# Shared three-slot PSUM ring for transposes, gram matrices and first layer; 40-row gram matmuls; field extension and row scaling moved to the Vector engine

A Trainium2 kernel in raw Bass, reviewed for correctness before it was run.

## The reference

~~~python
import numpy as np
import jax
import jax.numpy as jnp
def _softmax(x, axis=-1):
    return jax.nn.softmax(x, axis=axis)
def _gelu(x):
    return jax.nn.gelu(x, approximate=True)
def _silu(x):
    return jax.nn.silu(x)
def _sigmoid(x):
    return jax.nn.sigmoid(x)
def _layernorm(x, axis=-1, eps=1e-05):
    m = jnp.mean(x, axis=axis, keepdims=True)
    v = jnp.var(x, axis=axis, keepdims=True)
    return (x - m) / jnp.sqrt(v + eps)
def _scatter_add(tgt, idx, src, axis=0):
    return tgt.at[idx].add(src)
def _segment_sum(src, seg, n):
    return jax.ops.segment_sum(src, seg, n)
kernel_name = 'mk_rec_standalone_d1_rec_r8_0680d7'
def setup_inputs(seed: int=0):
    np.random.seed(seed)
    _w = jnp.asarray
    def _rec_inputs():
        import jax
        import jax.numpy as jnp
        _rk = jax.random.key(seed)
        r_x = -0.000154849 + 1.00019 * jax.random.normal(jax.random.fold_in(_rk, 1), (2048, 40, 64), jnp.float32)
        return r_x
    r_x = _rec_inputs()
    def _L0_rec_setup():
        import jax, jax.numpy as jnp
        import numpy as np
        N_FEATURE = 40
        EMBED_DIM = 64
        HIDDEN = 64
        OUT_DIM = 1
        BATCH = 256
        _ROW, _COL = np.triu_indices(N_FEATURE, k=1)
        ROW = jnp.asarray(_ROW)
        COL = jnp.asarray(_COL)
        key = jax.random.key(seed)
        ks = jax.random.split(key, 7)
        s_e = 1.0 / np.sqrt(EMBED_DIM)
        s_h = 1.0 / np.sqrt(HIDDEN)
        return {'x': jax.random.normal(ks[0], (BATCH, N_FEATURE, EMBED_DIM), jnp.float32), 'W1': jax.random.uniform(ks[1], (HIDDEN, EMBED_DIM), jnp.float32, -s_e, s_e), 'b1': jax.random.uniform(ks[2], (HIDDEN,), jnp.float32, -s_e, s_e), 'W2': jax.random.uniform(ks[3], (1, HIDDEN), jnp.float32, -s_h, s_h), 'b2': jax.random.uniform(ks[4], (1,), jnp.float32, -s_h, s_h), 'Wl': jax.random.uniform(ks[5], (OUT_DIM, EMBED_DIM), jnp.float32, -s_e, s_e), 'bl': jax.random.uniform(ks[6], (OUT_DIM,), jnp.float32, -s_e, s_e)}
    _L0_rec_all = _L0_rec_setup()
    _L0_rec_in = {k: v for k, v in _L0_rec_all.items() if k in ('W1', 'b1', 'W2', 'b2', 'Wl', 'bl')}
    del _L0_rec_all
    return {'r_x': r_x, 'L0_rec_W1': _L0_rec_in['W1'], 'L0_rec_b1': _L0_rec_in['b1'], 'L0_rec_W2': _L0_rec_in['W2'], 'L0_rec_b2': _L0_rec_in['b2'], 'L0_rec_Wl': _L0_rec_in['Wl'], 'L0_rec_bl': _L0_rec_in['bl']}
def reference(r_x, L0_rec_W1, L0_rec_b1, L0_rec_W2, L0_rec_b2, L0_rec_Wl, L0_rec_bl):
    import jax
    import jax.numpy as jnp
    def _L0_rec_ref(x, W1, b1, W2, b2, Wl, bl):
        import jax, jax.numpy as jnp
        import numpy as np
        N_FEATURE = 40
        EMBED_DIM = 64
        HIDDEN = 64
        OUT_DIM = 1
        BATCH = 256
        _ROW, _COL = np.triu_indices(N_FEATURE, k=1)
        ROW = jnp.asarray(_ROW)
        COL = jnp.asarray(_COL)
        p = x[:, ROW, :]
        q = x[:, COL, :]
        inner = p * q
        h = jax.nn.relu(jnp.einsum('bpe,he->bph', inner, W1) + b1)
        logits = jnp.einsum('bph,oh->bpo', h, W2) + b2
        attn = jax.nn.softmax(logits, axis=1)
        pooled = jnp.sum(inner * attn, axis=1)
        return pooled @ Wl.T + bl
    y = _L0_rec_ref(r_x, L0_rec_W1, L0_rec_b1, L0_rec_W2, L0_rec_b2, L0_rec_Wl, L0_rec_bl)
    return y
_drawn_inputs = setup_inputs
def setup_inputs(seed=0):
    import zlib
    import numpy as np
    out = dict(_drawn_inputs(seed))
    spreads = {}
    factors = {}
    for name, (base, spread) in spreads.items():
        noise = np.random.default_rng([zlib.crc32(name.encode()), seed]).standard_normal(out[name].shape)
        drawn = base * np.exp(spread * noise) if base else spread * noise
        out[name] = jnp.asarray(drawn.astype(out[name].dtype))
    for name, factor in factors.items():
        out[name] = (out[name] * factor).astype(out[name].dtype)
    return out
~~~

## The kernel before

This version passed the check below.

~~~python
from contextlib import ExitStack
import concourse.bass as bass
from concourse import mybir
F32 = mybir.dt.float32
ALU = mybir.AluOpType
ACT = mybir.ActivationFunctionType
AX_X = mybir.AxisListType.X
P = 128
def window_view(tile, offset, dims, rows=slice(0, P)):
    whole = tile[rows, :]
    return bass.AP(whole.tensor, whole.offset + offset, [list(whole.ap[0])] + dims)
def pair_attention_kernel(nc, x, w1, b1, w2, b2, wl, bl, y):
    BATCH, FIELDS, EMBED = x.shape
    HIDDEN = w1.shape[0]
    assert EMBED == HIDDEN == P // 2
    DUOS = BATCH // 2
    SHIFTS = FIELDS // 2 - 1
    SPAN = FIELDS // 2
    LAST = SPAN // 2
    HALF = SHIFTS * SPAN + LAST
    PAIRS = 2 * HALF
    EXT = FIELDS + SPAN
    STEP_DUOS = 2
    STEP = STEP_DUOS * PAIRS
    STEPS = DUOS // STEP_DUOS
    CHUNK_STEPS = 8
    CHUNK_DUOS = CHUNK_STEPS * STEP_DUOS
    CHUNKS = STEPS // CHUNK_STEPS
    ROUND_STEPS = 32
    ROUND_DUOS = ROUND_STEPS * STEP_DUOS
    ROUNDS = STEPS // ROUND_STEPS
    CHUNKS_PER_ROUND = ROUND_STEPS // CHUNK_STEPS
    TT = CHUNK_DUOS * FIELDS // P
    U = FIELDS // TT
    RING = 4
    INNER_RING = 8
    BANK = 512
    QUAD = 32
    TILE = P // 2
    GRAM_STORES = 8
    GRAM_PAIRS = CHUNK_DUOS // 2
    GRAM_END = GRAM_PAIRS * FIELDS
    assert P * TT == CHUNK_DUOS * FIELDS and U * TT == FIELDS and SPAN % TT == 0
    assert GRAM_END <= BANK and SPAN <= QUAD and ROUND_STEPS == QUAD
    with ExitStack() as ctx:
        def sb(name, shape, dt=F32):
            return ctx.enter_context(nc.sbuf_tensor(name, shape, dt))
        def pb(name, shape):
            return ctx.enter_context(nc.psum_tensor(name, shape, F32))
        def sem(name):
            return ctx.enter_context(nc.semaphore(name))
        ident = sb("ident", [P, P])
        w1_rows = sb("w1_rows", [P, P])
        w1_block = sb("w1_block", [P, P])
        w2_window = sb("w2_window", [P, 2 * QUAD - 1])
        wl_col = sb("wl_col", [P, 1])
        b1_col = sb("b1_col", [P, 1])
        b2_col = sb("b2_col", [P, 1])
        bl_col = sb("bl_col", [P, 1])
        x_rows = [sb(f"x_rows{s}", [P, TT, 2, EMBED]) for s in range(2)]
        xt = [sb(f"xt{s}", [P, CHUNK_DUOS * EXT]) for s in range(2)]
        inner = sb("inner", [P, INNER_RING * STEP])
        x_scaled = sb("x_scaled", [P, CHUNK_DUOS * FIELDS])
        gram_rows = [sb(f"gram_rows{s}", [P, 2, GRAM_PAIRS, FIELDS]) for s in range(2)]
        gram = sb("gram", [P, STEP_DUOS * SPAN * FIELDS])
        hidden = [sb(f"hidden{s}", [P, STEP]) for s in range(RING)]
        logits = sb("logits", [P, PAIRS])
        weight = sb("weight", [P, PAIRS])
        weighted = sb("weighted", [P, HALF])
        row_max = sb("row_max", [P, STEP_DUOS])
        exp_bias = sb("exp_bias", [P, STEP_DUOS])
        round_stats = sb("round_stats", [P, 4 * STEP_DUOS])
        stats = sb("stats", [P, 4 * STEP_DUOS, ROUNDS])
        maxima = sb("maxima", [ROUNDS, STEP_DUOS, 2, P // 2])
        top = sb("top", [ROUNDS, STEP_DUOS, P // 2])
        down = sb("down", [ROUNDS, STEP_DUOS, 2, P // 2])
        scale = sb("scale", [ROUNDS, STEP_DUOS * P])
        part = sb("part", [ROUNDS, 3, STEP_DUOS * P])
        total = sb("total", [ROUNDS, 3, P])
        weighted_sum = sb("weighted_sum", [ROUNDS, P])
        inverse = sb("inverse", [ROUNDS, P])
        ratio = sb("ratio", [ROUNDS, P])
        y_out = sb("y_out", [ROUNDS, P])
        h_bank = [pb(f"h_bank{n}", [P, 2 * BANK]) for n in range(2)]
        logit_bank = pb("logit_bank", [P, STEP_DUOS * BANK])
        turn_bank = pb("turn_bank", [P, 2 * BANK])
        zeroed = sem("zeroed")
        ident_ready = sem("ident_ready")
        w1_loaded = sem("w1_loaded")
        wl_loaded = sem("wl_loaded")
        b1_loaded = sem("b1_loaded")
        w2_loaded = sem("w2_loaded")
        offsets_loaded = sem("offsets_loaded")
        w1_turned = sem("w1_turned")
        w1_ready = sem("w1_ready")
        x_loaded = [sem(f"x_loaded{s}") for s in range(2)]
        turned = sem("turned")
        xt_ready = sem("xt_ready")
        scaled_ready = sem("scaled_ready")
        gram_ready = sem("gram_ready")
        gram_copied = sem("gram_copied")
        gram_stored = [sem(f"gram_stored{s}") for s in range(2)]
        gram_loaded = sem("gram_loaded")
        inner_ready = sem("inner_ready")
        h_ready = sem("h_ready")
        hidden_ready = sem("hidden_ready")
        steps_scored = sem("steps_scored")
        logits_kept = sem("logits_kept")
        max_ready = sem("max_ready")
        dve_chain = sem("dve_chain")
        bias_ready = sem("bias_ready")
        exp_done = sem("exp_done")
        sums_done = sem("sums_done")
        stats_kept = sem("stats_kept")
        stats_turned = sem("stats_turned")
        down_ready = sem("down_ready")
        scale_ready = sem("scale_ready")
        y_ready = sem("y_ready")
        y_stored = sem("y_stored")
        gram_dram = nc.dram_tensor("gram_dram", (ROUNDS, STEP_DUOS, 2, 2, ROUND_STEPS, SPAN, FIELDS), F32,
                                   kind="Internal").ap()
        def inner_to(s):
            return 5 * (s // 2 + 1)
        TURN_AT = 0
        TURN_COPY_AT = [0, 1, 2]
        GRAM_AT = 4
        GRAM_COPY_AT = 5
        KEEP_AT = 7
        EXP_AT = [4, 5]
        SUMS_AT = [13, 14]
        x_chunks = x.rearrange("(h c b) f e -> h c (b f e)", h=2, b=CHUNK_DUOS).rearrange(
            "h c (p t e) -> h c p t e", p=P, t=TT)
        y_dram = y.rearrange("(a r k) o -> r a (k o)", a=2, k=ROUND_DUOS)
        block = ctx.enter_context(nc.Block())
        @block.sync
        def _(sp):
            def load_chunk(n):
                for half in range(2):
                    sp.dma_start(x_rows[n % 2][:, :, half, :], x_chunks[half, n]).then_inc(x_loaded[n % 2], 16)
            def store_gram(n):
                sp.wait_ge(gram_copied, n + 1)
                r, k = n // CHUNKS_PER_ROUND, n % CHUNKS_PER_ROUND * CHUNK_STEPS
                for j in range(STEP_DUOS):
                    for half in range(2):
                        of = (2 * j + half) * QUAD
                        for ab in range(2):
                            sp.dma_start(
                                gram_dram[r, j, half, ab, k:k + CHUNK_STEPS].rearrange("k i n -> i k n"),
                                gram_rows[n % 2][of:of + SPAN, ab, :, :]).then_inc(gram_stored[n % 2], 16)
            def load_gram(r):
                for parity in range(2):
                    sp.wait_ge(gram_stored[parity], 16 * GRAM_STORES * CHUNKS_PER_ROUND // 2 * (r + 1))
                if r:
                    sp.wait_ge(stats_kept, r)
                for j in range(STEP_DUOS):
                    sp.dma_start(gram[:, j * SPAN * FIELDS:(j + 1) * SPAN * FIELDS],
                                 gram_dram[r, j].rearrange("h a k i n -> (h a k) (i n)")).then_inc(gram_loaded, 16)
            halves = [slice(half * HIDDEN, (half + 1) * HIDDEN) for half in range(2)]
            load_chunk(0)
            sp.wait_ge(zeroed, 1)
            for rows in halves:
                sp.dma_start(w1_rows[rows, rows], w1).then_inc(w1_loaded, 16)
            for rows in halves:
                sp.dma_start(wl_col[rows, :], wl.rearrange("o e -> e o")).then_inc(wl_loaded, 16)
            for rows in halves:
                sp.dma_start(b1_col[rows, :], b1.rearrange("(h o) -> h o", o=1)).then_inc(b1_loaded, 16)
            sp.wait_ge(zeroed, 2)
            for rows in halves:
                sp.dma_start(w2_window[rows, QUAD - 1:QUAD], w2.rearrange("o h -> h o")).then_inc(w2_loaded, 16)
            load_chunk(1)
            for column, value in ((b2_col, b2), (bl_col, bl)):
                sp.dma_start(column[:, :], value.rearrange("(h o) -> h o", o=1).to_broadcast([P, 1])).then_inc(
                    offsets_loaded, 16)
            for n in range(CHUNKS):
                if n + 2 < CHUNKS:
                    sp.wait_ge(turned, n + 1)
                    load_chunk(n + 2)
                store_gram(n)
                if n % CHUNKS_PER_ROUND == CHUNKS_PER_ROUND - 1:
                    load_gram(n // CHUNKS_PER_ROUND)
            sp.wait_ge(y_ready, 1)
            sp.dma_start(y_dram, y_out[:, :].rearrange("r (a k) -> r a k", a=2)).then_inc(y_stored, 16)
            sp.wait_ge(y_stored, 16)
        @block.gpsimd
        def _(pool):
            nc.gpsimd.memset(ident[:, :], 0.0).then_inc(ident_ready, 1)
            pool.wait_ge(ident_ready, 1)
            nc.gpsimd.affine_select(out=ident[:, :], in_=ident[:, :], compare_op=ALU.not_equal, fill=1.0,
                                    base=0, pattern=[[-1, P]], channel_multiplier=1).then_inc(ident_ready, 1)
        @block.tensor
        def _(pe):
            def turn_chunk(n):
                pe.wait_ge(x_loaded[n % 2], 32 * (n // 2 + 1))
                if n:
                    pe.wait_ge(gram_copied, n)
                for t in range(TT):
                    last = nc.tensor.transpose(turn_bank[:, t * P:(t + 1) * P],
                                               x_rows[n % 2][:, t, :, :].rearrange("p h e -> p (h e)"), ident[:, :])
                last.then_inc(turned, 1)
            def gram_matrix(n):
                pe.wait_ge(scaled_ready, n + 1)
                for m in range(GRAM_PAIRS):
                    for j in range(2):
                        duo = 2 * m + j
                        for half in range(2):
                            g = 2 * j + half
                            scaled_at = duo * FIELDS + half * SPAN
                            fields_at = duo * EXT + half * SPAN
                            for ab in range(2):
                                rows = slice(ab * EMBED, (ab + 1) * EMBED)
                                at = ab * BANK + m * FIELDS
                                last = nc.tensor.matmul(
                                    turn_bank[g * QUAD:g * QUAD + SPAN, at:at + FIELDS],
                                    x_scaled[rows, scaled_at:scaled_at + SPAN],
                                    xt[n % 2][rows, fields_at:fields_at + FIELDS], start=True, stop=True,
                                    tile_position=(ab * TILE, g * QUAD))
                last.then_inc(gram_ready, 1)
            def hidden_layer(s):
                for half in range(2):
                    if half == 0:
                        pe.wait_ge(inner_ready, inner_to(s))
                    if s:
                        pe.wait_ge(hidden_ready, 2 * s + half - 1)
                    for j in range(STEP_DUOS):
                        at = (s % INNER_RING) * STEP + j * PAIRS + half * HALF
                        for part in range(2):
                            to = j * TILE + part * QUAD
                            for ab in range(2):
                                rows = slice(ab * EMBED, (ab + 1) * EMBED)
                                of = ab * EMBED + part * QUAD
                                last = nc.tensor.matmul(
                                    h_bank[half][to:to + QUAD, ab * BANK:ab * BANK + HALF],
                                    w1_block[rows, of:of + QUAD], inner[rows, at:at + HALF], start=True, stop=True,
                                    tile_position=(ab * TILE, to))
                    last.then_inc(h_ready, 1)
            def score(s):
                pe.wait_ge(hidden_ready, 2 * (s + 1))
                if s == 0:
                    pe.wait_ge(w2_loaded, 2 * 16)
                k = s % ROUND_STEPS
                if k == 0 and s:
                    pe.wait_ge(logits_kept, s // ROUND_STEPS)
                first = ROUND_STEPS - 1 - k
                for half in range(2):
                    for ab in range(2):
                        g = 2 * half + ab
                        at = half * PAIRS + ab * HALF
                        for j in range(STEP_DUOS):
                            rows = slice(j * TILE, (j + 1) * TILE)
                            last = nc.tensor.matmul(
                                logit_bank[g * QUAD:(g + 1) * QUAD, j * BANK:j * BANK + HALF],
                                w2_window[rows, first:first + QUAD], hidden[s % RING][rows, at:at + HALF],
                                start=(k == 0), stop=(k == ROUND_STEPS - 1), tile_position=(j * TILE, g * QUAD))
                last.then_inc(steps_scored, 1)
            pe.wait_ge(ident_ready, 2)
            pe.wait_ge(zeroed, 3)
            turn_chunk(0)
            pe.wait_ge(w1_loaded, 2 * 16)
            nc.tensor.transpose(h_bank[0][:, 0:P], w1_rows[:, :], ident[:, :]).then_inc(w1_turned, 1)
            pe.wait_ge(w1_ready, 1)
            for s in range(STEPS):
                n, at = s // CHUNK_STEPS, s % CHUNK_STEPS
                hidden_layer(s)
                if s:
                    score(s - 1)
                else:
                    gram_matrix(0)
                late = n == 0
                if n + 1 < CHUNKS and at == GRAM_AT + late:
                    gram_matrix(n + 1)
                if n + 1 < CHUNKS and at == TURN_AT + late:
                    turn_chunk(n + 1)
            score(STEPS - 1)
            pe.wait_ge(stats_kept, ROUNDS)
            for n in range(4 * STEP_DUOS):
                last = nc.tensor.transpose(turn_bank[0:ROUNDS, n * P:(n + 1) * P], stats[:, n, :], ident[:, :])
            last.then_inc(stats_turned, 1)
        @block.scalar
        def _(act):
            def copy_turned(n, part):
                if part == 0:
                    act.wait_ge(turned, n + 1)
                    if n >= 2:
                        act.wait_ge(inner_ready, inner_to((n - 1) * CHUNK_STEPS - 1))
                        act.wait_ge(gram_ready, n - 1)
                if part < 2:
                    fields, at = ((FIELDS, 0), (SPAN, FIELDS))[part]
                    u = fields // TT
                    nc.scalar.copy(window_view(xt[n % 2], at, [[EXT, CHUNK_DUOS], [TT, u], [1, TT]]),
                                   window_view(turn_bank, 0, [[U, CHUNK_DUOS], [1, u], [P, TT]])).then_inc(xt_ready, 1)
                else:
                    if n == 0:
                        act.wait_ge(wl_loaded, 2 * 16)
                    else:
                        act.wait_ge(gram_ready, n)
                    nc.scalar.activation(
                        window_view(x_scaled, 0, [[FIELDS, CHUNK_DUOS], [TT, U], [1, TT]]),
                        window_view(turn_bank, 0, [[U, CHUNK_DUOS], [1, U], [P, TT]]),
                        ACT.Copy, scale=wl_col[:, 0:1]).then_inc(scaled_ready, 1)
            def copy_gram(n):
                act.wait_ge(gram_ready, n + 1)
                if n >= 2:
                    act.wait_ge(gram_stored[n % 2], 16 * GRAM_STORES * (n // 2))
                nc.scalar.copy(gram_rows[n % 2][:, :, :, :].rearrange("p a m n -> p a (m n)"),
                               turn_bank[:, :].rearrange("p (a n) -> p a n", a=2)[:, :, 0:GRAM_END]).then_inc(
                                   gram_copied, 1)
            def relu(s, half):
                if half == 0 and s >= RING:
                    act.wait_ge(steps_scored, s - RING + 1)
                act.wait_ge(h_ready, 2 * s + half + 1)
                nc.scalar.activation(
                    hidden[s % RING][:, half * PAIRS:(half + 1) * PAIRS].rearrange("p (a n) -> p a n", a=2),
                    h_bank[half][:, :].rearrange("p (a n) -> p a n", a=2)[:, :, 0:HALF],
                    ACT.Relu, bias=b1_col[:, 0:1]).then_inc(hidden_ready, 1)
            def exp_of_round(r, j):
                if j == 0:
                    act.wait_ge(bias_ready, r + 1)
                nc.scalar.activation(weight[:, j * HALF:(j + 1) * HALF], logits[:, j * HALF:(j + 1) * HALF], ACT.Exp,
                                     bias=exp_bias[:, j:j + 1],
                                     accum_out=round_stats[:, STEP_DUOS + j:STEP_DUOS + j + 1]).then_inc(exp_done, 1)
            for part in range(2):
                copy_turned(0, part)
            act.wait_ge(w1_turned, 1)
            nc.scalar.copy(w1_block[:, :], h_bank[0][:, 0:P]).then_inc(w1_ready, 1)
            copy_turned(0, 2)
            act.wait_ge(b1_loaded, 2 * 16)
            for s in range(STEPS):
                n, at = s // CHUNK_STEPS, s % CHUNK_STEPS
                for half in range(2):
                    relu(s, half)
                if s == 0:
                    copy_gram(0)
                for j in range(STEP_DUOS):
                    r, after = (s - EXP_AT[j]) // ROUND_STEPS, (s - EXP_AT[j]) % ROUND_STEPS
                    if r > 0 and after == 0:
                        exp_of_round(r - 1, j)
                late = n == 0
                if n + 1 < CHUNKS:
                    if at == GRAM_COPY_AT + late:
                        copy_gram(n + 1)
                    for part in range(3):
                        if at == TURN_COPY_AT[part] + late:
                            copy_turned(n + 1, part)
            for j in range(STEP_DUOS):
                exp_of_round(ROUNDS - 1, j)
            act.wait_ge(down_ready, 1)
            nc.scalar.activation(scale[:, :], down[:, :, :, :].rearrange("r j h s -> r (j h s)"), ACT.Exp).then_inc(
                scale_ready, 1)
        @block.vector
        def _(dve):
            def products(s):
                n, in_chunk = s // CHUNK_STEPS, s % CHUNK_STEPS
                if in_chunk == 0:
                    dve.wait_ge(xt_ready, 2 * (n + 1))
                if s >= INNER_RING:
                    dve.wait_ge(h_ready, (s - INNER_RING + 1) * 2)
                fields = xt[n % 2]
                to = (s % INNER_RING) * STEP
                at = in_chunk * STEP_DUOS * EXT
                for half in range(2):
                    nc.vector.tensor_tensor(
                        window_view(inner, to + half * HALF, [[PAIRS, STEP_DUOS], [SPAN, SHIFTS], [1, SPAN]]),
                        window_view(fields, at + half * SPAN, [[EXT, STEP_DUOS], [0, SHIFTS], [1, SPAN]]),
                        window_view(fields, at + half * SPAN + 1, [[EXT, STEP_DUOS], [1, SHIFTS], [1, SPAN]]),
                        ALU.mult).then_inc(inner_ready, 1)
                if s % 2:
                    to, at, duos = to - STEP, at - STEP_DUOS * EXT, 2 * STEP_DUOS
                    nc.vector.tensor_tensor(
                        window_view(inner, to + SHIFTS * SPAN, [[PAIRS, duos], [HALF, 2], [1, LAST]]),
                        window_view(fields, at, [[EXT, duos], [SPAN + LAST, 2], [1, LAST]]),
                        window_view(fields, at + SPAN, [[EXT, duos], [SPAN + LAST, 2], [1, LAST]]),
                        ALU.mult).then_inc(inner_ready, 1)
            def softmax_of_round(r):
                dve.wait_ge(steps_scored, (r + 1) * ROUND_STEPS)
                if r:
                    dve.wait_ge(exp_done, 2 * r)
                nc.vector.tensor_copy(logits[:, :].rearrange("p (j n) -> p j n", j=STEP_DUOS),
                                      logit_bank[:, :].rearrange("p (j n) -> p j n", j=STEP_DUOS)[:, :, 0:HALF]).then_inc(
                                          logits_kept, 1)
                dve.wait_ge(logits_kept, r + 1)
                nc.vector.reduce_max(row_max[:, :], logits[:, :].rearrange("p (j n) -> p j n", j=STEP_DUOS),
                                     AX_X).then_inc(max_ready, 1)
                if r == 0:
                    dve.wait_ge(offsets_loaded, 2 * 16)
                dve.wait_ge(max_ready, r + 1)
                nc.vector.tensor_scalar(round_stats[:, 0:STEP_DUOS], row_max[:, :], b2_col[:, 0:1], None,
                                        ALU.add).then_inc(dve_chain, 1)
                dve.wait_ge(dve_chain, r + 1)
                nc.vector.tensor_scalar(exp_bias[:, :], round_stats[:, 0:STEP_DUOS], -1.0, b2_col[:, 0:1],
                                        ALU.mult, ALU.add).then_inc(bias_ready, 1)
            def sums_of_round(r, j):
                dve.wait_ge(exp_done, 2 * r + j + 1)
                if j == 0:
                    dve.wait_ge(gram_loaded, 32 * (r + 1))
                main, of, gram_at = SHIFTS * SPAN, j * HALF, j * SPAN * FIELDS
                nc.vector.tensor_tensor_reduce(
                    out=weighted[:, 0:main].rearrange("p (d i) -> p d i", i=SPAN),
                    in0=weight[:, of:of + main].rearrange("p (d i) -> p d i", i=SPAN),
                    in1=window_view(gram, gram_at + 1, [[1, SHIFTS], [FIELDS + 1, SPAN]]),
                    scale=1.0, scalar=0.0, op0=ALU.mult, op1=ALU.add,
                    accum_out=round_stats[:, 4 + j:5 + j]).then_inc(sums_done, 1)
                for half in range(2):
                    rows = slice(half * P // 2, (half + 1) * P // 2)
                    nc.vector.tensor_tensor_reduce(
                        out=weighted[rows, main:HALF], in0=weight[rows, of + main:of + HALF],
                        in1=window_view(gram, gram_at + SPAN + half * LAST * (FIELDS + 1), [[FIELDS + 1, LAST]], rows),
                        scale=1.0, scalar=0.0, op0=ALU.mult, op1=ALU.add,
                        accum_out=round_stats[rows, 6 + j:7 + j]).then_inc(sums_done, 1)
                if j == STEP_DUOS - 1:
                    dve.wait_ge(sums_done, 6 * (r + 1))
                    nc.vector.tensor_copy(stats[:, :, r:r + 1],
                                          round_stats[:, :].rearrange("p (n o) -> p n o", o=1)).then_inc(stats_kept, 1)
                else:
                    dve.wait_ge(sums_done, 6 * r + 3)
            dve.memset(w1_rows[:, :], 0.0).then_inc(zeroed, 1)
            dve.memset(w2_window[:, :], 0.0).then_inc(zeroed, 1)
            dve.memset(turn_bank[:, TT * P:2 * BANK], 0.0).then_inc(zeroed, 1)
            for s in range(STEPS):
                products(s)
                r, after = s // ROUND_STEPS - 1, s % ROUND_STEPS
                if r >= 0:
                    if after == KEEP_AT:
                        softmax_of_round(r)
                    for j in range(STEP_DUOS):
                        if after == SUMS_AT[j]:
                            sums_of_round(r, j)
            softmax_of_round(ROUNDS - 1)
            for j in range(STEP_DUOS):
                sums_of_round(ROUNDS - 1, j)
            dve.wait_ge(stats_turned, 1)
            rounds = slice(0, ROUNDS)
            maximum = turn_bank[rounds, 0:2 * P].rearrange("r (j h s) -> r j h s", j=STEP_DUOS, h=2)
            sums = turn_bank[rounds, 2 * P:8 * P].rearrange("r (n q) -> r n q", n=3)
            chained = [ROUNDS]
            def chain(instruction):
                chained[0] += 1
                instruction.then_inc(dve_chain, 1)
                dve.wait_ge(dve_chain, chained[0])
            chain(nc.vector.tensor_copy(maxima[:, :, :, :], maximum))
            chain(nc.vector.tensor_tensor(top[:, :, :], maxima[:, :, 0, :], maxima[:, :, 1, :], ALU.max))
            nc.vector.tensor_tensor(down[:, :, :, :], maxima[:, :, :, :],
                                    window_view(top, 0, [[P // 2, STEP_DUOS], [0, 2], [1, P // 2]], rounds),
                                    ALU.subtract).then_inc(down_ready, 1)
            dve.wait_ge(scale_ready, 1)
            chain(nc.vector.tensor_tensor(part[:, :, :], sums,
                                          window_view(scale, 0, [[0, 3], [1, STEP_DUOS * P]], rounds), ALU.mult))
            parts = part[:, :, :].rearrange("r n (j h s) -> r (n j) h s", j=STEP_DUOS, h=2)
            chain(nc.vector.tensor_tensor(total[:, :, :].rearrange("r n (j s) -> r (n j) s", j=STEP_DUOS),
                                          parts[:, :, 0, :], parts[:, :, 1, :], ALU.add))
            chain(nc.vector.tensor_tensor(weighted_sum[:, :], total[:, 1, :], total[:, 2, :], ALU.add))
            chain(nc.vector.reciprocal(inverse[:, :], total[:, 0, :]))
            chain(nc.vector.tensor_tensor(ratio[:, :], weighted_sum[:, :], inverse[:, :], ALU.mult))
            nc.vector.tensor_scalar(y_out[:, :].rearrange("r (a k j) -> r j a k", a=2, j=STEP_DUOS),
                                    ratio[:, :].rearrange("r (j a k) -> r j a k", j=STEP_DUOS, a=2),
                                    bl_col[rounds, 0:1], None, ALU.add).then_inc(y_ready, 1)
_INS = ['r_x', 'L0_rec_W1', 'L0_rec_b1', 'L0_rec_W2', 'L0_rec_b2', 'L0_rec_Wl', 'L0_rec_bl']
def kernel(**inputs):
    import numpy as np
    import concourse.bacc as bacc
    from concourse.bass_utils import run_bass_kernel_spmd
    nc = bacc.Bacc("TRN2", target_bir_lowering=False, num_devices=1)
    arrays, args = {}, []
    for name in _INS:
        a = np.ascontiguousarray(inputs[name])
        arrays[f"in_{name}"] = a
        args.append(nc.dram_tensor(f"in_{name}", a.shape, mybir.dt.from_np(a.dtype), kind="ExternalInput").ap())
    y = nc.dram_tensor("out_y", (inputs['r_x'].shape[0], 1), F32, kind="ExternalOutput").ap()
    pair_attention_kernel(nc, *args, y)
    return run_bass_kernel_spmd(nc, [arrays], core_ids=[0]).results[0]["out_y"]
~~~

## The change

The change replaces the dedicated hidden-layer and transpose PSUM banks with one ring of three two-bank slots. The Tensor engine fills the slots in a fixed order and the Scalar engine empties them in the same order, counted by `slots_filled` and `slots_emptied`. The gram matrix of each duo becomes one 40x40 product per batch half, and the wrapped field order is restored by the stores to DRAM. A third `xt` buffer and earlier transposes give more lead time, and the Vector engine now writes the extended fields and the scaled rows, which takes two copies per chunk off the Scalar engine.

~~~diff
--- before.py
+++ after.py
@@ -33,16 +33,18 @@
     TT = CHUNK_DUOS * FIELDS // P
     U = FIELDS // TT
     RING = 4
     INNER_RING = 8
+    XT_RING = 3
+    SLOTS = 3
     BANK = 512
     QUAD = 32
     TILE = P // 2
-    GRAM_STORES = 8
+    GRAM_STORES = 12
     GRAM_PAIRS = CHUNK_DUOS // 2
     GRAM_END = GRAM_PAIRS * FIELDS
     assert P * TT == CHUNK_DUOS * FIELDS and U * TT == FIELDS and SPAN % TT == 0
-    assert GRAM_END <= BANK and SPAN <= QUAD and ROUND_STEPS == QUAD
+    assert GRAM_END <= BANK and FIELDS <= TILE and TT * P <= 2 * BANK and ROUND_STEPS == QUAD
     with ExitStack() as ctx:
         def sb(name, shape, dt=F32):
             return ctx.enter_context(nc.sbuf_tensor(name, shape, dt))
         def pb(name, shape):
@@ -57,9 +59,9 @@
         b1_col = sb("b1_col", [P, 1])
         b2_col = sb("b2_col", [P, 1])
         bl_col = sb("bl_col", [P, 1])
         x_rows = [sb(f"x_rows{s}", [P, TT, 2, EMBED]) for s in range(2)]
-        xt = [sb(f"xt{s}", [P, CHUNK_DUOS * EXT]) for s in range(2)]
+        xt = [sb(f"xt{s}", [P, CHUNK_DUOS * EXT]) for s in range(XT_RING)]
         inner = sb("inner", [P, INNER_RING * STEP])
         x_scaled = sb("x_scaled", [P, CHUNK_DUOS * FIELDS])
         gram_rows = [sb(f"gram_rows{s}", [P, 2, GRAM_PAIRS, FIELDS]) for s in range(2)]
         gram = sb("gram", [P, STEP_DUOS * SPAN * FIELDS])
@@ -80,31 +82,25 @@
         weighted_sum = sb("weighted_sum", [ROUNDS, P])
         inverse = sb("inverse", [ROUNDS, P])
         ratio = sb("ratio", [ROUNDS, P])
         y_out = sb("y_out", [ROUNDS, P])
-        h_bank = [pb(f"h_bank{n}", [P, 2 * BANK]) for n in range(2)]
+        slot = [pb(f"slot{n}", [P, 2 * BANK]) for n in range(SLOTS)]
         logit_bank = pb("logit_bank", [P, STEP_DUOS * BANK])
-        turn_bank = pb("turn_bank", [P, 2 * BANK])
         zeroed = sem("zeroed")
         ident_ready = sem("ident_ready")
         w1_loaded = sem("w1_loaded")
         wl_loaded = sem("wl_loaded")
         b1_loaded = sem("b1_loaded")
         w2_loaded = sem("w2_loaded")
         offsets_loaded = sem("offsets_loaded")
-        w1_turned = sem("w1_turned")
-        w1_ready = sem("w1_ready")
         x_loaded = [sem(f"x_loaded{s}") for s in range(2)]
-        turned = sem("turned")
+        slots_filled = sem("slots_filled")
+        slots_emptied = sem("slots_emptied")
         xt_ready = sem("xt_ready")
         scaled_ready = sem("scaled_ready")
-        gram_ready = sem("gram_ready")
-        gram_copied = sem("gram_copied")
         gram_stored = [sem(f"gram_stored{s}") for s in range(2)]
         gram_loaded = sem("gram_loaded")
         inner_ready = sem("inner_ready")
-        h_ready = sem("h_ready")
-        hidden_ready = sem("hidden_ready")
         steps_scored = sem("steps_scored")
         logits_kept = sem("logits_kept")
         max_ready = sem("max_ready")
         dve_chain = sem("dve_chain")
@@ -120,12 +116,26 @@
         gram_dram = nc.dram_tensor("gram_dram", (ROUNDS, STEP_DUOS, 2, 2, ROUND_STEPS, SPAN, FIELDS), F32,
                                    kind="Internal").ap()
         def inner_to(s):
             return 5 * (s // 2 + 1)
-        TURN_AT = 0
-        TURN_COPY_AT = [0, 1, 2]
-        GRAM_AT = 4
-        GRAM_COPY_AT = 5
+        TURN_AT = -12
+        GRAM_AT = -7
+        SPREAD_AT = -3
+        gram_after = {max(n * CHUNK_STEPS + GRAM_AT, 1 + n): n for n in range(CHUNKS)}
+        turn_after = {n * CHUNK_STEPS + TURN_AT: n for n in range(2, CHUNKS)}
+        spread_after = {max(n * CHUNK_STEPS + SPREAD_AT, 1 + n): n for n in range(1, CHUNKS)}
+        place = {("turn", 0): 0, ("weights", 0): 1, ("turn", 1): 2}
+        for s in range(STEPS):
+            place["layer", s, 0] = len(place)
+            place["layer", s, 1] = len(place)
+            if s in gram_after:
+                place["gram", gram_after[s]] = len(place)
+            if s in turn_after:
+                place["turn", turn_after[s]] = len(place)
+        def count_to(*what):
+            return place[what] + 1
+        def banks_of(*what):
+            return slot[place[what] % SLOTS]
         KEEP_AT = 7
         EXP_AT = [4, 5]
         SUMS_AT = [13, 14]
         x_chunks = x.rearrange("(h c b) f e -> h c (b f e)", h=2, b=CHUNK_DUOS).rearrange(
@@ -137,17 +147,20 @@
             def load_chunk(n):
                 for half in range(2):
                     sp.dma_start(x_rows[n % 2][:, :, half, :], x_chunks[half, n]).then_inc(x_loaded[n % 2], 16)
             def store_gram(n):
-                sp.wait_ge(gram_copied, n + 1)
+                sp.wait_ge(slots_emptied, count_to("gram", n))
                 r, k = n // CHUNKS_PER_ROUND, n % CHUNKS_PER_ROUND * CHUNK_STEPS
                 for j in range(STEP_DUOS):
                     for half in range(2):
-                        of = (2 * j + half) * QUAD
-                        for ab in range(2):
-                            sp.dma_start(
-                                gram_dram[r, j, half, ab, k:k + CHUNK_STEPS].rearrange("k i n -> i k n"),
-                                gram_rows[n % 2][of:of + SPAN, ab, :, :]).then_inc(gram_stored[n % 2], 16)
+                        of = j * TILE + half * SPAN
+                        for to, at, count in ((0, 0, FIELDS),) if half == 0 else ((0, SPAN, SPAN), (SPAN, 0, SPAN)):
+                            for ab in range(2):
+                                sp.dma_start(
+                                    gram_dram[r, j, half, ab, k:k + CHUNK_STEPS, :, to:to + count].rearrange(
+                                        "k i n -> i k n"),
+                                    gram_rows[n % 2][of:of + SPAN, ab, :, at:at + count]).then_inc(
+                                        gram_stored[n % 2], 16)
             def load_gram(r):
                 for parity in range(2):
                     sp.wait_ge(gram_stored[parity], 16 * GRAM_STORES * CHUNKS_PER_ROUND // 2 * (r + 1))
                 if r:
@@ -172,9 +185,9 @@
                 sp.dma_start(column[:, :], value.rearrange("(h o) -> h o", o=1).to_broadcast([P, 1])).then_inc(
                     offsets_loaded, 16)
             for n in range(CHUNKS):
                 if n + 2 < CHUNKS:
-                    sp.wait_ge(turned, n + 1)
+                    sp.wait_ge(slots_filled, count_to("turn", n))
                     load_chunk(n + 2)
                 store_gram(n)
                 if n % CHUNKS_PER_ROUND == CHUNKS_PER_ROUND - 1:
                     load_gram(n // CHUNKS_PER_ROUND)
@@ -188,54 +201,52 @@
             nc.gpsimd.affine_select(out=ident[:, :], in_=ident[:, :], compare_op=ALU.not_equal, fill=1.0,
                                     base=0, pattern=[[-1, P]], channel_multiplier=1).then_inc(ident_ready, 1)
         @block.tensor
         def _(pe):
+            def wait_for_slot(*what):
+                if place[what] >= SLOTS:
+                    pe.wait_ge(slots_emptied, place[what] - SLOTS + 1)
             def turn_chunk(n):
                 pe.wait_ge(x_loaded[n % 2], 32 * (n // 2 + 1))
-                if n:
-                    pe.wait_ge(gram_copied, n)
+                wait_for_slot("turn", n)
                 for t in range(TT):
-                    last = nc.tensor.transpose(turn_bank[:, t * P:(t + 1) * P],
+                    last = nc.tensor.transpose(banks_of("turn", n)[:, t * P:(t + 1) * P],
                                                x_rows[n % 2][:, t, :, :].rearrange("p h e -> p (h e)"), ident[:, :])
-                last.then_inc(turned, 1)
+                last.then_inc(slots_filled, 1)
             def gram_matrix(n):
                 pe.wait_ge(scaled_ready, n + 1)
+                wait_for_slot("gram", n)
                 for m in range(GRAM_PAIRS):
                     for j in range(2):
                         duo = 2 * m + j
-                        for half in range(2):
-                            g = 2 * j + half
-                            scaled_at = duo * FIELDS + half * SPAN
-                            fields_at = duo * EXT + half * SPAN
-                            for ab in range(2):
-                                rows = slice(ab * EMBED, (ab + 1) * EMBED)
-                                at = ab * BANK + m * FIELDS
-                                last = nc.tensor.matmul(
-                                    turn_bank[g * QUAD:g * QUAD + SPAN, at:at + FIELDS],
-                                    x_scaled[rows, scaled_at:scaled_at + SPAN],
-                                    xt[n % 2][rows, fields_at:fields_at + FIELDS], start=True, stop=True,
-                                    tile_position=(ab * TILE, g * QUAD))
-                last.then_inc(gram_ready, 1)
-            def hidden_layer(s):
-                for half in range(2):
-                    if half == 0:
-                        pe.wait_ge(inner_ready, inner_to(s))
-                    if s:
-                        pe.wait_ge(hidden_ready, 2 * s + half - 1)
-                    for j in range(STEP_DUOS):
-                        at = (s % INNER_RING) * STEP + j * PAIRS + half * HALF
-                        for part in range(2):
-                            to = j * TILE + part * QUAD
-                            for ab in range(2):
-                                rows = slice(ab * EMBED, (ab + 1) * EMBED)
-                                of = ab * EMBED + part * QUAD
-                                last = nc.tensor.matmul(
-                                    h_bank[half][to:to + QUAD, ab * BANK:ab * BANK + HALF],
-                                    w1_block[rows, of:of + QUAD], inner[rows, at:at + HALF], start=True, stop=True,
-                                    tile_position=(ab * TILE, to))
-                    last.then_inc(h_ready, 1)
+                        for ab in range(2):
+                            rows = slice(ab * EMBED, (ab + 1) * EMBED)
+                            at = ab * BANK + m * FIELDS
+                            last = nc.tensor.matmul(
+                                banks_of("gram", n)[j * TILE:j * TILE + FIELDS, at:at + FIELDS],
+                                x_scaled[rows, duo * FIELDS:(duo + 1) * FIELDS],
+                                xt[n % XT_RING][rows, duo * EXT:duo * EXT + FIELDS], start=True, stop=True,
+                                tile_position=(ab * TILE, j * TILE))
+                last.then_inc(slots_filled, 1)
+            def first_layer(s, half):
+                if half == 0:
+                    pe.wait_ge(inner_ready, inner_to(s))
+                wait_for_slot("layer", s, half)
+                banks = banks_of("layer", s, half)
+                for j in range(STEP_DUOS):
+                    at = (s % INNER_RING) * STEP + j * PAIRS + half * HALF
+                    for part in range(2):
+                        to = j * TILE + part * QUAD
+                        for ab in range(2):
+                            rows = slice(ab * EMBED, (ab + 1) * EMBED)
+                            of = ab * EMBED + part * QUAD
+                            last = nc.tensor.matmul(
+                                banks[to:to + QUAD, ab * BANK:ab * BANK + HALF],
+                                w1_block[rows, of:of + QUAD], inner[rows, at:at + HALF], start=True, stop=True,
+                                tile_position=(ab * TILE, to))
+                last.then_inc(slots_filled, 1)
             def score(s):
-                pe.wait_ge(hidden_ready, 2 * (s + 1))
+                pe.wait_ge(slots_emptied, count_to("layer", s, 1))
                 if s == 0:
                     pe.wait_ge(w2_loaded, 2 * 16)
                 k = s % ROUND_STEPS
                 if k == 0 and s:
@@ -252,110 +263,101 @@
                                 w2_window[rows, first:first + QUAD], hidden[s % RING][rows, at:at + HALF],
                                 start=(k == 0), stop=(k == ROUND_STEPS - 1), tile_position=(j * TILE, g * QUAD))
                 last.then_inc(steps_scored, 1)
             pe.wait_ge(ident_ready, 2)
-            pe.wait_ge(zeroed, 3)
             turn_chunk(0)
             pe.wait_ge(w1_loaded, 2 * 16)
-            nc.tensor.transpose(h_bank[0][:, 0:P], w1_rows[:, :], ident[:, :]).then_inc(w1_turned, 1)
-            pe.wait_ge(w1_ready, 1)
+            nc.tensor.transpose(banks_of("weights", 0)[:, 0:P], w1_rows[:, :], ident[:, :]).then_inc(slots_filled, 1)
+            turn_chunk(1)
+            pe.wait_ge(slots_emptied, count_to("weights", 0))
             for s in range(STEPS):
-                n, at = s // CHUNK_STEPS, s % CHUNK_STEPS
-                hidden_layer(s)
+                first_layer(s, 0)
+                first_layer(s, 1)
                 if s:
                     score(s - 1)
-                else:
-                    gram_matrix(0)
-                late = n == 0
-                if n + 1 < CHUNKS and at == GRAM_AT + late:
-                    gram_matrix(n + 1)
-                if n + 1 < CHUNKS and at == TURN_AT + late:
-                    turn_chunk(n + 1)
+                if s in gram_after:
+                    gram_matrix(gram_after[s])
+                if s in turn_after:
+                    turn_chunk(turn_after[s])
             score(STEPS - 1)
             pe.wait_ge(stats_kept, ROUNDS)
+            pe.wait_ge(slots_emptied, len(place))
             for n in range(4 * STEP_DUOS):
-                last = nc.tensor.transpose(turn_bank[0:ROUNDS, n * P:(n + 1) * P], stats[:, n, :], ident[:, :])
+                last = nc.tensor.transpose(slot[0][0:ROUNDS, n * P:(n + 1) * P], stats[:, n, :], ident[:, :])
             last.then_inc(stats_turned, 1)
         @block.scalar
         def _(act):
-            def copy_turned(n, part):
-                if part == 0:
-                    act.wait_ge(turned, n + 1)
-                    if n >= 2:
-                        act.wait_ge(inner_ready, inner_to((n - 1) * CHUNK_STEPS - 1))
-                        act.wait_ge(gram_ready, n - 1)
-                if part < 2:
-                    fields, at = ((FIELDS, 0), (SPAN, FIELDS))[part]
-                    u = fields // TT
-                    nc.scalar.copy(window_view(xt[n % 2], at, [[EXT, CHUNK_DUOS], [TT, u], [1, TT]]),
-                                   window_view(turn_bank, 0, [[U, CHUNK_DUOS], [1, u], [P, TT]])).then_inc(xt_ready, 1)
-                else:
-                    if n == 0:
-                        act.wait_ge(wl_loaded, 2 * 16)
-                    else:
-                        act.wait_ge(gram_ready, n)
-                    nc.scalar.activation(
-                        window_view(x_scaled, 0, [[FIELDS, CHUNK_DUOS], [TT, U], [1, TT]]),
-                        window_view(turn_bank, 0, [[U, CHUNK_DUOS], [1, U], [P, TT]]),
-                        ACT.Copy, scale=wl_col[:, 0:1]).then_inc(scaled_ready, 1)
+            def copy_turned(n):
+                act.wait_ge(slots_filled, count_to("turn", n))
+                if n >= XT_RING:
+                    act.wait_ge(inner_ready, inner_to((n - XT_RING + 1) * CHUNK_STEPS - 1))
+                    act.wait_ge(slots_filled, count_to("gram", n - XT_RING))
+                nc.scalar.copy(window_view(xt[n % XT_RING], 0, [[EXT, CHUNK_DUOS], [TT, U], [1, TT]]),
+                               window_view(banks_of("turn", n), 0, [[U, CHUNK_DUOS], [1, U], [P, TT]])).then_inc(
+                                   slots_emptied, 1)
             def copy_gram(n):
-                act.wait_ge(gram_ready, n + 1)
+                act.wait_ge(slots_filled, count_to("gram", n))
                 if n >= 2:
                     act.wait_ge(gram_stored[n % 2], 16 * GRAM_STORES * (n // 2))
                 nc.scalar.copy(gram_rows[n % 2][:, :, :, :].rearrange("p a m n -> p a (m n)"),
-                               turn_bank[:, :].rearrange("p (a n) -> p a n", a=2)[:, :, 0:GRAM_END]).then_inc(
-                                   gram_copied, 1)
+                               banks_of("gram", n)[:, :].rearrange("p (a n) -> p a n", a=2)[:, :, 0:GRAM_END]).then_inc(
+                                   slots_emptied, 1)
             def relu(s, half):
                 if half == 0 and s >= RING:
                     act.wait_ge(steps_scored, s - RING + 1)
-                act.wait_ge(h_ready, 2 * s + half + 1)
+                act.wait_ge(slots_filled, count_to("layer", s, half))
                 nc.scalar.activation(
                     hidden[s % RING][:, half * PAIRS:(half + 1) * PAIRS].rearrange("p (a n) -> p a n", a=2),
-                    h_bank[half][:, :].rearrange("p (a n) -> p a n", a=2)[:, :, 0:HALF],
-                    ACT.Relu, bias=b1_col[:, 0:1]).then_inc(hidden_ready, 1)
+                    banks_of("layer", s, half)[:, :].rearrange("p (a n) -> p a n", a=2)[:, :, 0:HALF],
+                    ACT.Relu, bias=b1_col[:, 0:1]).then_inc(slots_emptied, 1)
             def exp_of_round(r, j):
                 if j == 0:
                     act.wait_ge(bias_ready, r + 1)
                 nc.scalar.activation(weight[:, j * HALF:(j + 1) * HALF], logits[:, j * HALF:(j + 1) * HALF], ACT.Exp,
                                      bias=exp_bias[:, j:j + 1],
                                      accum_out=round_stats[:, STEP_DUOS + j:STEP_DUOS + j + 1]).then_inc(exp_done, 1)
-            for part in range(2):
-                copy_turned(0, part)
-            act.wait_ge(w1_turned, 1)
-            nc.scalar.copy(w1_block[:, :], h_bank[0][:, 0:P]).then_inc(w1_ready, 1)
-            copy_turned(0, 2)
+            copy_turned(0)
+            act.wait_ge(slots_filled, count_to("weights", 0))
+            nc.scalar.copy(w1_block[:, :], banks_of("weights", 0)[:, 0:P]).then_inc(slots_emptied, 1)
+            copy_turned(1)
             act.wait_ge(b1_loaded, 2 * 16)
             for s in range(STEPS):
-                n, at = s // CHUNK_STEPS, s % CHUNK_STEPS
-                for half in range(2):
-                    relu(s, half)
-                if s == 0:
-                    copy_gram(0)
+                relu(s, 0)
+                relu(s, 1)
+                if s in gram_after:
+                    copy_gram(gram_after[s])
+                if s in turn_after:
+                    copy_turned(turn_after[s])
                 for j in range(STEP_DUOS):
                     r, after = (s - EXP_AT[j]) // ROUND_STEPS, (s - EXP_AT[j]) % ROUND_STEPS
                     if r > 0 and after == 0:
                         exp_of_round(r - 1, j)
-                late = n == 0
-                if n + 1 < CHUNKS:
-                    if at == GRAM_COPY_AT + late:
-                        copy_gram(n + 1)
-                    for part in range(3):
-                        if at == TURN_COPY_AT[part] + late:
-                            copy_turned(n + 1, part)
             for j in range(STEP_DUOS):
                 exp_of_round(ROUNDS - 1, j)
             act.wait_ge(down_ready, 1)
             nc.scalar.activation(scale[:, :], down[:, :, :, :].rearrange("r j h s -> r (j h s)"), ACT.Exp).then_inc(
                 scale_ready, 1)
         @block.vector
         def _(dve):
+            def extend(n):
+                dve.wait_ge(slots_emptied, count_to("turn", n))
+                whole = xt[n % XT_RING][:, :].rearrange("p (d f) -> p d f", f=EXT)
+                nc.vector.tensor_copy(whole[:, :, FIELDS:EXT], whole[:, :, 0:SPAN]).then_inc(xt_ready, 1)
+            def scale_rows(n):
+                if n == 0:
+                    dve.wait_ge(wl_loaded, 2 * 16)
+                else:
+                    dve.wait_ge(slots_filled, count_to("gram", n - 1))
+                whole = xt[n % XT_RING][:, :].rearrange("p (d f) -> p d f", f=EXT)
+                nc.vector.tensor_scalar(x_scaled[:, :].rearrange("p (d f) -> p d f", f=FIELDS), whole[:, :, 0:FIELDS],
+                                        wl_col[:, 0:1], None, ALU.mult).then_inc(scaled_ready, 1)
             def products(s):
                 n, in_chunk = s // CHUNK_STEPS, s % CHUNK_STEPS
                 if in_chunk == 0:
-                    dve.wait_ge(xt_ready, 2 * (n + 1))
+                    dve.wait_ge(xt_ready, n + 1)
                 if s >= INNER_RING:
-                    dve.wait_ge(h_ready, (s - INNER_RING + 1) * 2)
-                fields = xt[n % 2]
+                    dve.wait_ge(slots_filled, count_to("layer", s - INNER_RING, 1))
+                fields = xt[n % XT_RING]
                 to = (s % INNER_RING) * STEP
                 at = in_chunk * STEP_DUOS * EXT
                 for half in range(2):
                     nc.vector.tensor_tensor(
@@ -413,11 +415,16 @@
                 else:
                     dve.wait_ge(sums_done, 6 * r + 3)
             dve.memset(w1_rows[:, :], 0.0).then_inc(zeroed, 1)
             dve.memset(w2_window[:, :], 0.0).then_inc(zeroed, 1)
-            dve.memset(turn_bank[:, TT * P:2 * BANK], 0.0).then_inc(zeroed, 1)
+            extend(0)
             for s in range(STEPS):
                 products(s)
+                if s == 1:
+                    scale_rows(0)
+                if s in spread_after:
+                    extend(spread_after[s])
+                    scale_rows(spread_after[s])
                 r, after = s // ROUND_STEPS - 1, s % ROUND_STEPS
                 if r >= 0:
                     if after == KEEP_AT:
                         softmax_of_round(r)
@@ -428,10 +435,10 @@
             for j in range(STEP_DUOS):
                 sums_of_round(ROUNDS - 1, j)
             dve.wait_ge(stats_turned, 1)
             rounds = slice(0, ROUNDS)
-            maximum = turn_bank[rounds, 0:2 * P].rearrange("r (j h s) -> r j h s", j=STEP_DUOS, h=2)
-            sums = turn_bank[rounds, 2 * P:8 * P].rearrange("r (n q) -> r n q", n=3)
+            maximum = slot[0][rounds, 0:2 * P].rearrange("r (j h s) -> r j h s", j=STEP_DUOS, h=2)
+            sums = slot[0][rounds, 2 * P:8 * P].rearrange("r (n q) -> r n q", n=3)
             chained = [ROUNDS]
             def chain(instruction):
                 chained[0] += 1
                 instruction.then_inc(dve_chain, 1)
~~~

## The check

The check is the build for the chip, then a run in the instruction-level simulator with its race detector on. The run must end, and the outputs must be finite and agree with the reference within bounds. The ways it can end:

A. it passes
B. a data race: two accesses to the same memory (SBUF, PSUM or DRAM) that nothing orders, a PSUM bank conflict among them
C. a semaphore race: a wait that different increments can meet, or an increment or clear that is not ordered with a wait and can change what the wait sees
D. deadlock or hang: instructions wait on each other for ever, whether the build finds the cycle, the simulator stops, or the run times out
E. NaN or inf turns up in an output or on the way
F. wrong values: finite, but they differ from the reference by more than the check allows
G. a read of memory that was never written or still holds another tile's data, or an access out of bounds
H. the build refuses the kernel: no space, an operand or instruction that the hardware rules do not allow, or a check of the builder such as low-precision accumulation
I. the chip stops the program with an error

## The review, before the run

Sizes: 512 steps, 64 chunks, 16 rounds, `HALF` 390, `EXT` 60, `TT` 5, `GRAM_END` 320.

**Slot ring.** `place` starts turn 0, weights, turn 1 = 0, 1, 2. Layers 0 and 1 take 3 to 6, gram 0 is 7, layer 2 is 8 and 9, gram 1 is 10, and turn 2 is 15.
- The PE issues layer, layer, gram, turn in each step. ACT empties in that same order.
- Each semaphore has one incrementing engine, so a count identifies one item.
- `pe.wait_ge(slots_emptied, place[what] - SLOTS + 1)` is exactly the release of the slot's previous tenant.
- Gram steps (1, 2, 9, 17, ...) and turn steps (4, 12, ...) never coincide.
- The total is 3 + 1024 + 64 + 62 = 1153 = `len(place)`, the final wait before slot 0 is reused.

**PSUM space and collisions.** Six slot banks plus two logit banks make eight. The two row tiles `ab` write different banks. ACT reads a slot only after its fill increment.

**Removed memset.** `copy_gram` reads all 128 partitions, but gram writes only rows 0–39 and 64–103. Gram 0 lands in slot 1 (7 % 3). Layer (0,1), place 4, already wrote that slot on all four quadrants, columns 0–389 of both banks. The copy needs columns 0–319. Gram 1 also lands in slot 1, and by then every slot has held a layer. The spare rows hold finite stale values, since `start=True` clears written-bits and not data (the Trainium skill, PSUM page). They are never stored.

**Dropped `zeroed, 3` wait.** The memset of `w1_rows` reaches the PE through `sp.wait_ge(zeroed, 1)`, the DMA and `w1_loaded`. `w2_window` goes the same way with `zeroed, 2`. The order is transitive, not direct, but complete.

**`xt`, three buffers.** `copy_turned(n)` waits for `inner_to((n - XT_RING + 1) * CHUNK_STEPS - 1)` = 20(n−2), which is every product of chunk n−3. It also waits for gram n−3, which itself waited for `scale_rows(n-3)`. `extend(n)` waits for that copy, then increments `xt_ready`. `products` waits for n+1, one increment per chunk. The source and destination of `extend` are disjoint columns.

**`x_scaled`.** `scale_rows(n)` waits for gram n−1, and the PE waits for `scaled_ready` n+1. `wl_loaded` is now waited on by the Vector engine, the new reader.

**`inner`, `hidden`.** `products(s)` waits for layer (s−8, 1). `relu` still waits for `steps_scored` s−3. `score` waits for both relus.

**Gram layout.** Duo 2m+j goes to rows j·64, columns m·40. Half 0 stores columns 0–39. Half 1 stores rows 20–39 with columns 20–39 into n 0–19 and columns 0–19 into n 20–39. That matches the former extended order. There are 12 stores per chunk, `GRAM_STORES = 12`. `load_gram` waits for 384(r+1) per parity, which is two chunks of 192. The half-1 stores interleave in DRAM but share no byte.

**Tile position.** K=64, M=40 at (0/64, 0/64) fits a 64x64 tile, and the output starts at partition 0 or 64.

**Deadlock.**
- Gram n follows PE step 8n−7 and needs `scale_rows(n)` after `products(8n-3)`. That product needs only layer 8n−11.
- At a round edge, `score(32r)` waits for logits kept after `products(32r+7)`. That needs layer 32r−1, turn 4r+1 (step 32r−4) and gram 4r (step 32r−7), all earlier.
- Exp at ACT step 32r+4 waits for the same Vector work, which does not need that step.
- At start, gram 1 (step 2) needs `scale_rows(1)` after `products(5)`. That needs gram 0 only.
- SP issues `load_chunk(n+2)` after turn n and after `store_gram(n-1)`, whose gram sits at step 8n−15. The load is needed at step 8n+4. `load_gram(r)` waits for sums at step 32r+14, before the next load it delays is needed at 32r+36.

**Numerics.** The arithmetic is the same fp32. One multiply moved between engines.

**Least trusted place.** The all-partition `copy_gram` read without the memset depends on where gram 0 falls in `place`. It closes with the numbers above.

Chances: A 87, B 4, C 1, D 3, E 1, F 1, G 1, H 2, I 0.

Forecast: A

## The result

The version passed the check. It also gave the right result on a Trainium2 chip.

## Why

The ring holds because one order drives both ends. The PE issues layer, layer, gram, turn in each step (gram and turn only where the step has one), and the Scalar engine empties in that same order. Each of `slots_filled` and `slots_emptied` is incremented by one engine only, so value k+1 names item k of `place`. `pe.wait_ge(slots_emptied, place[what] - SLOTS + 1)` is then exactly the release of the slot's former tenant. If ACT emptied a turn before a gram of the same step while the PE filled them the other way round, a count would stand for the wrong item. Here a gram and a turn never share a step (gram 1, 2, 9, 17, …; turn 4, 12, …).

The riskiest place is the dropped memset of `turn_bank`. `copy_gram` reads all 128 partitions, columns 0–319 of both banks, while gram writes rows 0–39 and 64–103 only. Gram 0 has place 7, slot 1. Layer (0, 1) has place 4, also slot 1, and it wrote every partition and columns 0–389 of both banks. Matmuls with `start=True` clear written-bits and leave the data, so the spare rows hold old finite numbers, and no store touches those rows.

That rests on the `1 + n` in `gram_after`. With `n` there, gram 0 would follow step 0 at place 5, slot 2. Slot 2 would then have held only turn 1, that is columns 0–639. Columns 128–319 of the second bank would never have been written in the spare rows, and the copy would read them. This variant was not run.

**`GRAM_STORES = 12`.** Half 0 now makes one store per `ab` and half 1 makes two, for two duos: 2·(2 + 4) = 12. The same constant sets the wait in `load_gram` (384(r+1) per parity) and the reuse wait of `gram_rows` in `copy_gram`, 192·(n // 2). Had it stayed 8, both waits could have passed before the last stores landed (not run).

**Wrapped field order.** Half 1 stores columns 20–39 into n 0–19 and columns 0–19 into n 20–39. The old matmul read `xt` from field 20 on through the extension, which gives the same order. Swapping the two `at` values, so that half 1 is stored unwrapped, would give finite wrong values (not run); the order of the two tuples alone does not matter.

**`xt`.** `copy_turned(n)` overwrites buffer n % 3 only after 20(n−2) products, which ends chunk n−3, and after gram n−3. Gram n−3 had waited for `scale_rows(n-3)`, so these three readers are finished; `extend(n-3)`, which also reads the buffer, came before the products through `xt_ready`. Gram reads only columns 0–39, so `extend` clashes with no PE read.

**Deadlock.** In PE order, layer 8n−11 comes before gram n at step 8n−7 (for n from 2 on). In Vector order, `products(8n-3)` comes before `scale_rows(n)`. The PE at gram n waits for `scale_rows(n)`. The Vector engine on its way there needs nothing later in PE order than layer 8n−11, already behind the PE. With `GRAM_AT = -12`, gram n would stand before layer 8n−11 and the two engines would wait on each other (not run).

**Start of the kernel.** The PE no longer waits on `zeroed`. The SP queue's waits before its loads, followed by `w1_loaded` and `w2_loaded`, give the order transitively.

The check and the chip run show that the whole holds. They test no line alone: no variant was run. Neither says whether the kernel became faster.

## On a chip

This version also gave the right result on a Trainium2 chip, so the simulator's verdict stood there. The check counts a PSUM bank conflict among the data races; the Trainium skill's PSUM page says that such collisions raise an error and spoil data on the chip. Here the code's semaphores order every fill and emptying of a slot, but how many chip runs were made is not shown.

## The review in hindsight

The forecast was right. The step that decided it was the removed memset: "Gram 0 lands in slot 1 (7 % 3). Layer (0,1), place 4, already wrote that slot on all four quadrants, columns 0–389 of both banks." It replaced a guess about uninitialised PSUM by a place number, a row range and a column range.

The deadlock part was also worked with step numbers for both engines, including the round edge and the SP queue.

One real gap is the reuse of `gram_rows`. The review counted `GRAM_STORES = 12` against `load_gram`, but never traced the wait in `copy_gram`, `16 * GRAM_STORES * (n // 2)`, which uses the same constant to guard the buffer before it is overwritten. It comes out right: n // 2 earlier chunks of that parity, 192 each.

The review also did not say how near the memset question came to failing. One step earlier, gram 0 would have fallen in slot 2.

## What to carry to other kernels

When dedicated PSUM banks become a shared ring and an initialising memset goes, compute for each slot which partial writer comes first and what earlier tenant filled the rows and columns that the full-width copy reads. Check that producer and consumer walk the ring in the same order and that each counting semaphore has one incrementing engine. When the number of stores per trip changes, follow the constant into every wait that uses it. When work moves to an engine that runs ahead, check that its last dependency lies earlier in the waiter's own program.
